# A change to a kernel

A Trainium2 kernel in Tile for eight cores. Each change is traced through the code before it is run; then its result is given, and at the end why.

## The inputs

From the reference program:

~~~python
kernel_name = 'mk_prb_d1_jaxref_r8_17d8d5'
_drawn_inputs = setup_float32
def setup_float32(seed: int=0):
    np.random.seed(seed)
    _w = jnp.asarray
    def _L0_attn_setup():
        import jax, jax.numpy as jnp
        import numpy as np
        D_MODEL = 128
        NUM_HEADS = 16
        D_HEAD = 64
        N_CTX = 256
        BATCH = 4
        NEG_INF = -10000000000.0
        key = jax.random.key(0)
        k1, k2, k3, k4, k5 = jax.random.split(key, 5)
        s = 1.0 / np.sqrt(D_MODEL).astype(np.float32)
        x = jax.random.normal(k1, (BATCH, N_CTX, D_MODEL), dtype=jnp.float32)
        W_K = jax.random.normal(k2, (NUM_HEADS, D_HEAD, D_MODEL), dtype=jnp.float32) * s
        W_Q = jax.random.normal(k3, (NUM_HEADS, D_HEAD, D_MODEL), dtype=jnp.float32) * s
        W_V = jax.random.normal(k4, (NUM_HEADS, D_HEAD, D_MODEL), dtype=jnp.float32) * s
        W_O = jax.random.normal(k5, (D_MODEL, NUM_HEADS * D_HEAD), dtype=jnp.float32) * s
        return {'x': x, 'W_K': W_K, 'W_Q': W_Q, 'W_V': W_V, 'W_O': W_O}
    _L0_attn_in = _L0_attn_setup()
    def _L0_ffn_setup():
        import jax, jax.numpy as jnp
        import numpy as np
        NUM_EXPERTS_TOTAL = 9
        TOP_K = 2
        key = jax.random.key(0)
        k0, k1, k2, k3, k4 = jax.random.split(key, 5)
        B, S, H, I = (2, 256, 128, 352)
        E = NUM_EXPERTS_TOTAL
        x = jax.random.normal(k0, (B, S, H), dtype=jnp.float32)
        Wr = jax.random.normal(k1, (H, E), dtype=jnp.float32) * 0.02
        Wg = jax.random.normal(k2, (E, H, I), dtype=jnp.float32) * 0.02
        Wu = jax.random.normal(k3, (E, H, I), dtype=jnp.float32) * 0.02
        Wd = jax.random.normal(k4, (E, I, H), dtype=jnp.float32) * 0.02
        return {'x': x, 'Wr': Wr, 'Wg': Wg, 'Wu': Wu, 'Wd': Wd}
    _L0_ffn_in = _L0_ffn_setup()
    _d = {'L0_attn_x': _L0_attn_in['x'], 'L0_attn_W_K': _L0_attn_in['W_K'], 'L0_attn_W_Q': _L0_attn_in['W_Q'], 'L0_attn_W_V': _L0_attn_in['W_V'], 'L0_attn_W_O': _L0_attn_in['W_O'], 'L0_ffn_Wr': _L0_ffn_in['Wr'], 'L0_ffn_Wg': _L0_ffn_in['Wg'], 'L0_ffn_Wu': _L0_ffn_in['Wu'], 'L0_ffn_Wd': _L0_ffn_in['Wd']}
    _x0 = _d['L0_attn_x']
    _d['L0_attn_x'] = jax.random.normal(jax.random.fold_in(jax.random.key(0), 1), (2, 1024, 128), dtype=_x0.dtype)
    del _x0
    return _d
def setup_float32(seed=0):
    import zlib
    import numpy as np
    out = dict(_drawn_inputs(seed))
    spreads = {}
    factors = {'L0_ffn_Wr': 8.0, 'L0_ffn_Wg': 8.0, 'L0_ffn_Wu': 8.0, 'L0_ffn_Wd': 8.0}
    for name, (base, spread) in spreads.items():
        noise = np.random.default_rng([zlib.crc32(name.encode()), seed]).standard_normal(out[name].shape)
        drawn = base * np.exp(spread * noise) if base else spread * noise
        out[name] = jnp.asarray(drawn.astype(out[name].dtype))
    for name, factor in factors.items():
        out[name] = (out[name] * factor).astype(out[name].dtype)
    return out
def setup_inputs():
    return {k: jnp.asarray(v).astype(jnp.bfloat16) for k, v in setup_float32(0).items()}
~~~

## The kernel

This version passes the check below.

~~~python
from contextlib import ExitStack
from concourse import bass, mybir
from concourse.libnrt import (
    PhysicalAddress,
    get_dma_mask_from_physical,
    logical_to_physical_core_id,
)
F32 = mybir.dt.float32
BF = mybir.dt.bfloat16
I32 = mybir.dt.int32
U32 = mybir.dt.uint32
AF = mybir.ActivationFunctionType
ALU = mybir.AluOpType
AX = mybir.AxisListType
ET = mybir.EngineType
CORES = 8
GROUP = 4
NE = 9
INTER = 352
N_PRE = 4
LAG = 2
DEPTH = 3
SCORE_BOUND4 = 236.0
def input_shard_spec():
    heads = ("core_b", "hbm")
    return {
        "L0_attn_x": ("core_a", None, None),
        "L0_attn_W_K": (heads, None, None),
        "L0_attn_W_Q": (heads, None, None),
        "L0_attn_W_V": (heads, None, None),
        "L0_attn_W_O": (None, heads),
    }
def _engines(src, dst, want, taken):
    free = get_dma_mask_from_physical(src, dst) & ~taken
    mine = [e for e in range(16) if free >> e & 1][:want]
    assert len(mine) == want
    return sum(1 << e for e in mine)
def _chip(arm):
    rank = arm.logical % CORES
    base = arm.logical - rank
    phys = [
        logical_to_physical_core_id((base + k) % 128, arm.node_id_4, trn_type="TRN2")
        for k in range(CORES)
    ]
    assert phys[rank] == arm.pa.phys
    return rank, phys
def kernel(tc, ins, outs):
    with tc.manual_schedule(engines={ET.PE, ET.Activation, ET.DVE, ET.Pool}):
        _body(tc, ins, outs)
def _body(tc, ins, outs):
    nc = tc.nc
    x, wk, wq, wv, wo = (ins["L0_attn_" + k] for k in ("x", "W_K", "W_Q", "W_V", "W_O"))
    wr, wg, wu, wd = (ins["L0_ffn_" + k] for k in ("Wr", "Wg", "Wu", "Wd"))
    out = outs[0]
    units = [("p", e, None) for e in range(NE)] + [
        ("q", e, e + 1 if e + 1 < NE else None) for e in range(0, NE, 2)
    ]
    cw_d = nc.dram_tensor("cw_d", [NE, 256], BF)
    with (
        tc.sbuf_pool(name="cst", bufs=1) as cst,
        tc.sbuf_pool(name="wrk", bufs=3) as wrk,
        tc.sbuf_pool(name="ptp", bufs=5) as ptp,
        tc.collective(
            replica_groups=[list(range(CORES))],
            shared_outs=[
                (recv := cst.tile([128, GROUP, 256], BF, name="recv"))[:],
                (gath := cst.tile([128, CORES, 256], BF, name="gath"))[:],
            ],
            sems=2,
        ) as cc,
        tc.psum_pool(name="ps_z", bufs=2) as ps_z,
    ):
        phase = ExitStack()
        ps_s = phase.enter_context(tc.psum_pool(name="ps_s", bufs=2))
        ps_m = phase.enter_context(tc.psum_pool(name="ps_m", bufs=2))
        xs = cst.tile([128, 8, 128], BF, name="xs")
        xflat = x[0]
        wqs = cst.tile([128, 2, 128], BF, name="wqs")
        wks = cst.tile([128, 2, 128], BF, name="wks")
        wvs = cst.tile([128, 2, 128], BF, name="wvs")
        wos = cst.tile([128, 256], BF, name="wos")
        def load_x(eng, h):
            eng.dma_start(
                out=xs[:, 4 * h : 4 * h + 4, :],
                in_=xflat[512 * h : 512 * h + 512, :].rearrange("(p t) d -> p t d", p=128),
            )
        def load_w(eng, s, w):
            eng.dma_start(out=s[:], in_=w.rearrange("(i j) h d -> (j h) i d", j=2))
        load_x(nc.sync, 0)
        load_w(nc.scalar, wqs, wq)
        load_w(nc.sync, wks, wk)
        load_x(nc.scalar, 1)
        load_w(nc.sync, wvs, wv)
        nc.sync.dma_start(out=wos[:], in_=wo[:, :])
        pid = nc.sync.partition_id()
        xm = cst.tile([128, 2, 128], BF, name="xm")
        nc.sync.dma_start(
            out=xm[:],
            in_=xflat[bass.ds((pid % GROUP) * 256, 256), :].rearrange("(p t) d -> p t d", p=128),
        )
        wrs = cst.tile([128, NE], BF, name="wrs")
        nc.sync.dma_start(out=wrs[:], in_=wr[:, :])
        wgs = cst.tile([128, NE, INTER], BF, name="wgs")
        nc.sync.dma_start(out=wgs[:], in_=wg.rearrange("e d i -> d e i"))
        wus = cst.tile([128, NE, INTER], BF, name="wus")
        nc.sync.dma_start(out=wus[:], in_=wu.rearrange("e d i -> d e i"))
        wds = cst.tile([128, NE, 3, 128], BF, name="wds")
        nc.sync.dma_start(
            out=wds[:, :, 0:2, :], in_=wd[:, 0:256, :].rearrange("e (p c) h -> p e c h", c=2)
        )
        nc.sync.dma_start(
            out=wds[0:96, :, 2, :], in_=wd[:, 256:352, :].rearrange("e p h -> p e h")
        )
        nc.scalar.preload_act_table_set("natural_log_exp_and_others")
        wtile = cst.tile([128, 512], BF, name="wtile")
        nc.vector.memset(wtile[:], 0.0)
        cwp = cst.tile([128, 2, 128], BF, name="cwp")
        nc.vector.memset(cwp[:], 0.0)
        ident = cst.tile([128, 128], BF, name="ident")
        nc.gpsimd.memset(ident[:], 1.0)
        nc.gpsimd.affine_select(
            out=ident[:], in_=ident[:], pattern=[[1, 128]], compare_op=ALU.is_equal,
            fill=0.0, base=0, channel_multiplier=-1,
        )
        eps = cst.tile([128, 1], F32, name="eps")
        nc.gpsimd.memset(eps[:], 1e-5)
        ones_b = cst.tile([128, 128], BF, name="ones_b")
        nc.gpsimd.memset(ones_b[:], 1.0 / 128.0)
        ones_f = cst.tile([128, 1], F32, name="ones_f")
        nc.gpsimd.memset(ones_f[:], 1.0)
        vaug = cst.tile([128, 8, 4, 65], BF, name="vaug")
        nc.gpsimd.memset(vaug[:, :, :, 64:65], 1.0)
        iota9 = cst.tile([128, NE], F32, name="iota9")
        nc.gpsimd.iota(iota9[:], pattern=[[1, NE]], base=0, channel_multiplier=0,
                       allow_small_or_imprecise_dtypes=True)
        def warm(n, size=512):
            wp = ps_z.tile([128, 512], F32, name="z")
            for _ in range(n):
                nc.tensor.matmul(wp[:, 0:size], lhsT=wtile[:, 0:128], rhs=wtile[:, 0:size], start=True, stop=True)
        wqkT = cst.tile([128, 2, 2, 128], BF, name="wqkT")
        wvoT = cst.tile([128, 2, 2, 128], BF, name="wvoT")
        wvT, woT = wvoT[:, 0], wvoT[:, 1]
        xnT = cst.tile([128, 1024], BF, name="xnT")
        st = cst.tile([128, 10, 6], F32, name="st")
        mv = cst.tile([128, 10, 2], F32, name="mv")
        rstd = cst.tile([128, 10], F32, name="rstd")
        xn = cst.tile([128, 8, 128], BF, name="xn")
        QT = cst.tile([128, 2, 1024], BF, name="QT")
        KT = cst.tile([128, 2, 1024], BF, name="KT")
        def stats(src, k0, k1, base):
            for t in range(k0, k1):
                nc.vector.bn_stats(st[:, t, :], src[:, t - base, :])
        def aggr(k0, k1):
            for t in range(k0, k1):
                nc.vector.bn_aggr(mv[:, t, :], st[:, t, :])
        def inv_std(k0, k1):
            nc.scalar.activation(rstd[:, k0:k1], mv[:, k0:k1, 1], AF.Ln, bias=eps[:])
            nc.scalar.activation(rstd[:, k0:k1], rstd[:, k0:k1], AF.Exp, scale=-0.5)
        def normed(eng, dst, src, k):
            eng.tensor_scalar(
                out=dst, in0=src, scalar1=mv[:, k, 0:1], scalar2=rstd[:, k : k + 1],
                op0=ALU.subtract, op1=ALU.mult,
            )
        def project(h, i, qk, eng, head=0, again=0):
            cols = slice(512 * h, 512 * h + 512)
            pp = ps_m.tile([128, 512], F32, name="m")
            for _ in range(1 + again):
                nc.tensor.matmul(pp[:], lhsT=wqkT[:, qk, i, :], rhs=xnT[:, cols], start=True, stop=True)
            dst = (QT, KT)[qk]
            if head:
                copy(eng, dst[:, i, 512 * h : 512 * h + head], pp[:, 0:head])
            copy(eng, dst[:, i, 512 * h + head : 512 * h + 512], pp[:, head:512])
        def copy(eng, dst, src):
            if eng is nc.scalar:
                eng.copy(dst, src)
            else:
                eng.tensor_copy(dst, src)
        def values(kb, eng, again=0):
            pp = ps_m.tile([128, 2, 256], F32, name="m")
            for u in [0] * again + [0, 1]:
                nc.tensor.matmul(
                    pp[:, u, :], lhsT=xnT[:, 128 * (kb + u) : 128 * (kb + u) + 128],
                    rhs=wvT.rearrange("p a b -> p (a b)"), start=True, stop=True,
                )
            copy(eng, vaug[:, kb : kb + 2, :, 0:64], pp[:].rearrange("p u (h d) -> p u h d", d=64))
        warm(4)
        pw = ps_m.tile([128, 2, 2, 128], F32, name="m")
        for k, w in enumerate((wqs, wks)):
            for i in range(2):
                nc.tensor.matmul(pw[:, k, i, :], lhsT=w[:, i, :], rhs=ident[:], start=True, stop=True)
            if k == 0:
                warm(2, 128)
        mm = ps_s.tile([128, 2, 512], F32, name="s")
        for i in range(2):
            for j in range(2):
                r = slice(64 * j, 64 * j + 64)
                nc.tensor.matmul(mm[:, j, 128 * i : 128 * i + 128], lhsT=wqs[r, i, :], rhs=wks[r, i, :],
                                 start=True, stop=True)
        stats(xs, 0, 4, 0)
        aggr(0, 4)
        inv_std(0, 4)
        nc.scalar.copy(wqkT[:], pw[:])
        mb = cst.tile([128, 2, 256], BF, name="mb")
        nc.scalar.copy(mb[:], mm[:, :, 0:256])
        stats(xs, 4, 7, 0)
        warm(2)
        warm(1, 256)
        pv = ps_m.tile([128, 2, 2, 128], F32, name="m")
        for i in range(2):
            nc.tensor.matmul(pv[:, 0, i, :], lhsT=wvs[:, i, :], rhs=ident[:], start=True, stop=True)
        for i in range(2):
            nc.tensor.matmul(pv[:, 1, i, :], lhsT=wos[:, 128 * i : 128 * i + 128], rhs=ident[:],
                             start=True, stop=True)
        normed(nc.gpsimd, xn[:, 3, :], xs[:, 3, :], 3)
        for t in range(3):
            normed(nc.vector, xn[:, t, :], xs[:, t, :], t)
        stats(xs, 7, 8, 0)
        aggr(4, 8)
        pts = [ps_z.tile([128, 256], F32, name="z") for _ in range(2)]
        for t in range(4):
            for u in range(2):
                nc.tensor.matmul(pts[u][:].rearrange("d (p t) -> d t p", t=4)[:, t, :], lhsT=xn[:, t, :],
                                 rhs=ident[:, 64 * u : 64 * u + 64], start=True, stop=True)
        nc.scalar.copy(xnT[:, 0:256], pts[0][:])
        nc.vector.tensor_copy(xnT[:, 256:512], pts[1][:])
        inv_std(4, 8)
        nc.vector.tensor_copy(wvoT[:], pv[:])
        for t in range(4, 6):
            normed(nc.gpsimd, xn[:, t, :], xs[:, t, :], t)
        project(0, 0, 0, nc.scalar)
        project(0, 0, 1, nc.vector, 128)
        for t in range(6, 8):
            normed(nc.vector, xn[:, t, :], xs[:, t, :], t)
        gg = ps_z.tile([128, 512], F32, name="z")
        for k in range(4):
            m_h = mb[:, k % 2, 128 * (k // 2) : 128 * (k // 2) + 128]
            nc.tensor.matmul(gg[:, 128 * k : 128 * k + 128], lhsT=m_h, rhs=m_h, start=True, stop=True)
        gsb = cst.tile([128, 512], BF, name="gsb")
        nc.scalar.copy(gsb[:], gg[:])
        warm(1)
        zn = cst.tile([128, 8, 256], BF, name="zn")
        zT = cst.tile([128, GROUP, 2, 256], BF, name="zT")
        op = cst.tile([128, GROUP, 2, 128], BF, name="op")
        def m_bank(shape, dtype):
            return ps_m.tile(shape, dtype, name="m")
        def project_a(c, bank=m_bank):
            pt = bank([128, 2, 256], BF)
            for u in range(2):
                for i in range(2):
                    nc.tensor.transpose(pt[:, i, 128 * u : 128 * u + 128],
                                        zn[:, 2 * c + u, 128 * i : 128 * i + 128], ident[:])
            nc.vector.tensor_copy(zT[:, c, :, :], pt[:])
        def project_b(c, bank=m_bank):
            po = bank([128, 2, 128], F32)
            for t in range(2):
                for i in range(2):
                    nc.tensor.matmul(
                        po[:, t, :],
                        lhsT=zT[:, c, i, :].rearrange("h (p t) -> h t p", t=2)[:, t, :],
                        rhs=woT[:, i, :], start=i == 0, stop=i == 1,
                    )
            nc.vector.tensor_copy(op[:, c, :, :], po[:])
        def scores(qg, hp, kb):
            q0 = max(512 * qg, 128 * kb)
            n = 512 * qg + 512 - q0
            sp = ps_s.tile([128, 2, 512], F32, name="s")
            for j in range(2):
                r = slice(64 * j, 64 * j + 64)
                nc.tensor.matmul(sp[:, j, 0:n], lhsT=KT[r, hp, 128 * kb : 128 * kb + 128],
                                 rhs=QT[r, hp, q0 : q0 + n], start=True, stop=True)
            pt = ptp.tile([128, 2, 512], BF, name="pt")
            nc.scalar.activation(pt[:, :, 0:n], sp[:, :, 0:n], AF.Exp, scale=0.125)
            if 128 * kb >= 512 * qg:
                nc.gpsimd.affine_select(
                    out=pt[:, :, 0:128], in_=pt[:, :, 0:128], pattern=[[0, 2], [1, 128]],
                    compare_op=ALU.is_ge, fill=0.0, base=0, channel_multiplier=-1,
                )
            return pt, q0
        zps = {}
        def weigh(qg, hp, kb, pt, q0):
            if kb == 0:
                zps[qg, hp] = [ps_z.tile([128, 2, 2, 65], F32, name="z") for _ in range(2)]
            zp = zps[qg, hp]
            for qt in range(q0 // 128, 4 * qg + 4):
                w = qt - 4 * qg
                for j in range(2):
                    nc.tensor.matmul(
                        zp[w // 2][:, w % 2, j, :],
                        lhsT=pt[:, j, 128 * qt - q0 : 128 * qt - q0 + 128],
                        rhs=vaug[:, kb, 2 * hp + j, :],
                        start=kb == 0 and w % 2 == 0 and j == 0,
                        stop=kb == qt and w % 2 == 1 and j == 1,
                        skip_group_check=True,
                    )
            if kb >= 4 * qg and kb % 2:
                v = kb % 4 // 2
                rs = wrk.tile([128, 2, 2, 1], F32, name="rs")
                nc.vector.reciprocal(rs[:], zp[v][:, :, :, 64:65])
                qt = 4 * qg + 2 * v
                nc.vector.tensor_tensor(
                    out=zn[:, qt : qt + 2, 128 * hp : 128 * hp + 128].rearrange("p a (j d) -> p a j d", d=64),
                    in0=zp[v][:, :, :, 0:64],
                    in1=rs[:].to_broadcast([128, 2, 2, 64]),
                    op=ALU.mult,
                )
        okf = cst.tile([1, 4], F32, name="okf")
        oki = cst.tile([1, 1], I32, name="oki")
        g4 = cst.tile([128, 4], F32, name="g4")
        gsq = cst.tile([128, 512], BF, name="gsq")
        def bound0():
            nc.gpsimd.tensor_tensor(out=gsq[:], in0=gsb[:], in1=gsb[:], op=ALU.mult)
        def bound1():
            nc.vector.tensor_reduce(out=g4[:], in_=gsq[:].rearrange("p (k c) -> p k c", k=4), axis=AX.X, op=ALU.add)
        def bound():
            g1 = ps_m.tile([128, 512], F32, name="m")
            nc.tensor.matmul(g1[0:1, 0:4], lhsT=ones_f[:], rhs=g4[:], start=True, stop=True)
            nc.vector.tensor_scalar(out=okf[:], in0=g1[0:1, 0:4], scalar1=SCORE_BOUND4, scalar2=None, op0=ALU.is_le)
            nc.vector.tensor_reduce(out=oki[:], in_=okf[:], axis=AX.X, op=ALU.min)
        def second_half():
            pt = ps_m.tile([128, 512], F32, name="m")
            for t in range(4):
                nc.tensor.matmul(pt[:].rearrange("d (p t) -> d t p", t=4)[:, t, :], lhsT=xn[:, 4 + t, :], rhs=ident[:],
                             start=True, stop=True)
            nc.vector.tensor_copy(xnT[:, 512:1024], pt[:])
        xmT = cst.tile([128, 2, 128], BF, name="xmT")
        wrh = cst.tile([128, 2, NE], BF, name="wrh")
        wrc = cst.tile([128, NE], F32, name="wrc")
        lg = cst.tile([128, 2, NE], F32, name="lg")
        mx = cst.tile([128, 2, 8], F32, name="mx")
        ix = cst.tile([128, 2, 8], U32, name="ix")
        ixf = cst.tile([128, 2, 2], F32, name="ixf")
        dl = cst.tile([128, 2, 1], F32, name="dl")
        w2 = cst.tile([128, 2, 2], F32, name="w2")
        ex = cst.tile([128, 2, 1], F32, name="ex")
        den = cst.tile([128, 2, 1], F32, name="den")
        cw = cst.tile([128, 2, NE], F32, name="cw")
        c2 = cst.tile([128, 2, NE], F32, name="c2")
        xnm = cst.tile([128, 2, 128], BF, name="xnm")
        xmn = cst.tile([128, 256], BF, name="xmn")
        cwT = cst.tile([128, 256], BF, name="cwT")
        cwb = cst.tile([128, NE, 256], BF, name="cwb")
        xe = cst.tile([128, NE, 256], BF, name="xe")
        def stats_m():
            stats(xm, 8, 10, 8)
            aggr(8, 10)
        def center():
            mu = ps_m.tile([128, NE], F32, name="m")
            nc.tensor.matmul(mu[:], lhsT=ones_b[:], rhs=wrs[:], start=True, stop=True)
            nc.vector.tensor_tensor(out=wrc[:], in0=wrs[:], in1=mu[:], op=ALU.subtract)
        def route0():
            pt = ps_m.tile([128, 2, 128], BF, name="m")
            for t in range(2):
                nc.tensor.transpose(pt[:, t, :], xm[:, t, :], ident[:])
            nc.vector.tensor_copy(wrh[:, 0, :], wrc[:])
            nc.vector.tensor_copy(xmT[:], pt[:])
            nc.vector.tensor_tensor(out=wrh[:, 1, :], in0=wrc[:], in1=wrh[:, 0, :], op=ALU.subtract)
        def route1b():
            for t in range(2):
                normed(nc.gpsimd, xnm[:, t, :], xm[:, t, :], 8 + t)
        def route1():
            lp = ps_m.tile([128, 2, NE], F32, name="m")
            for t in range(2):
                for k in range(2):
                    nc.tensor.matmul(lp[:, t, :], lhsT=xmT[:, t, :], rhs=wrh[:, k, :], start=k == 0, stop=k == 1)
            nc.vector.tensor_copy(lg[:], lp[:])
        def route2():
            for t in range(2):
                nc.vector.max(mx[:, t, :], lg[:, t, :])
            for t in range(2):
                nc.vector.max_index(ix[:, t, :], mx[:, t, :], lg[:, t, :])
            nc.vector.tensor_sub(dl[:], mx[:, :, 1:2], mx[:, :, 0:1])
            nc.vector.tensor_copy(ixf[:], ix[:, :, 0:2])
            nc.vector.tensor_mul(dl[:], dl[:], rstd[:, 8:10].rearrange("p (t o) -> p t o", o=1))
            nc.scalar.activation(ex[:], dl[:], AF.Exp)
        def route2b():
            nc.vector.tensor_scalar(out=den[:], in0=ex[:], scalar1=1.0, scalar2=None, op0=ALU.add)
            nc.vector.reciprocal(w2[:, :, 0:1], den[:])
            nc.vector.tensor_mul(w2[:, :, 1:2], ex[:], w2[:, :, 0:1])
            for t in range(2):
                for k, dst in ((0, cw), (1, c2)):
                    nc.gpsimd.tensor_scalar(out=dst[:, t, :], in0=iota9[:], scalar1=ixf[:, t, k : k + 1],
                                            scalar2=w2[:, t, k : k + 1], op0=ALU.is_equal, op1=ALU.mult)
            nc.gpsimd.tensor_add(cwp[:, :, 0:NE], cw[:], c2[:])
        def route3():
            pt = ps_m.tile([128, 2, 128], BF, name="m")
            for t in range(2):
                nc.tensor.transpose(pt[:, t, :], xnm[:, t, :], ident[:])
            nc.vector.tensor_copy(xmn[:], pt[:].rearrange("p a b -> p (a b)"))
        def route4():
            pt = ps_m.tile([128, 2, 128], BF, name="m")
            for t in range(2):
                nc.tensor.transpose(pt[:, t, :], cwp[:, t, :], ident[:])
            nc.vector.tensor_copy(cwT[0:NE, :], pt[0:NE].rearrange("p a b -> p (a b)"))
            nc.sync.dma_start(out=cw_d[:, :], in_=cwT[0:NE, :])
            nc.sync.dma_start(
                out=cwb[:], in_=cw_d[:, :].rearrange("(o e) t -> o e t", o=1).to_broadcast([128, NE, 256])
            )
        def gated(e0, e1):
            nc.gpsimd.tensor_tensor(
                out=xe[:, e0:e1, :], in0=cwb[:, e0:e1, :],
                in1=xmn[:].rearrange("p (o t) -> p o t", o=1).to_broadcast([128, e1 - e0, 256]), op=ALU.mult,
            )
        def cols(w, e, c):
            if c == 2:
                return w[:, e, 256:352]
            return w[:, e, 0:256].rearrange("d (p c) -> d c p", c=2)[:, c, :]
        def members(unit):
            kind, a, b = unit
            if kind == "p":
                return 128, [(a, 0), (a, 1)]
            return 96, [(a, 2)] + ([(b, 2)] if b is not None else [])
        def first(dst, unit, w, rhs):
            rows, mem = members(unit)
            for k, (e, c) in enumerate(mem):
                nc.tensor.matmul(dst[0:rows, 256 * k : 256 * k + 256], lhsT=cols(w, e, c), rhs=rhs(e),
                                 start=True, stop=True)
            return rows, 256 * len(mem)
        up = {}
        def upward(n_u):
            rows, mem = members(units[n_u])
            pu = ps_m.tile([128, 512], F32, name="m")
            _, n = first(pu, units[n_u], wus, lambda e: xmn[:])
            us = cst.tile([128, 512], BF, name="us%d" % n_u)
            e0, e1 = mem[0][0], mem[-1][0]
            if e0 == e1 and len(mem) == 2:
                g = cwb[0:rows, e0 : e0 + 1, :].to_broadcast([rows, 2, 256])
            else:
                g = cwb[0:rows, e0 : e1 + 1, :]
            nc.vector.tensor_tensor(
                out=us[0:rows, 0:n].rearrange("p (k t) -> p k t", t=256),
                in0=pu[0:rows, 0:n].rearrange("p (k t) -> p k t", t=256), in1=g, op=ALU.mult,
            )
            up[n_u] = us
        S, V = nc.scalar, nc.vector
        fill = {
            0: [lambda: values(0, V, 2), second_half],
            1: [lambda: values(2, S, 1), lambda: project(1, 0, 0, V, 0, 1)],
            2: [stats_m, center],
            3: [lambda: inv_std(8, 10), route0],
            4: [route1, bound0, route1b],
            5: [route2, lambda: project(1, 0, 1, V)],
            6: [route2b, lambda: values(4, V)],
            7: [lambda: values(6, V)],
            8: [lambda: project(0, 1, 0, V), route3],
            9: [lambda: project(0, 1, 1, V)],
            11: [route4],
            12: [lambda: project(1, 1, 0, V)],
            13: [bound1],
            14: [lambda: gated(2, 3)],
            15: [bound, lambda: project(1, 1, 1, V), lambda: gated(3, 4)],
            16: [lambda: project_a(0), lambda: gated(4, 6)],
            17: [lambda: project_b(0), lambda: upward(9), lambda: gated(6, 8)],
            18: [lambda: project_a(1), lambda: upward(10), lambda: gated(8, 9)],
            19: [lambda: project_b(1), lambda: upward(11)],
            20: [lambda: upward(12), lambda: gated(1, 2)],
            21: [lambda: upward(13), lambda: gated(0, 1)],
        }
        steps = [(qg, hp, kb) for hp in range(2) for qg in range(2) for kb in range(4 * qg + 4)]
        live = []
        for k, s in enumerate(steps):
            live.append(s + scores(*s))
            late = len(live) > LAG and 0 < live[0][2] < 4 * live[0][0]
            if late:
                weigh(*live.pop(0))
            for f in fill.get(k - 1, []):
                f()
            if len(live) > LAG:
                weigh(*live.pop(0))
        hid = {}
        order = [9, 10, 11, 12, 2, 3, 13, 4, 5, 6, 7, 8, 0, 1]
        def hidden(n_u, bank):
            unit = units[n_u]
            pg = bank()
            u_ap = up[n_u] if n_u in up else bank()
            rows, n = first(pg, unit, wgs, lambda e: xmn[:])
            if n_u not in up:
                first(u_ap, unit, wus, lambda e: xe[:, e, :])
            gs = wrk.tile([128, 512], BF, name="gs")
            nc.scalar.activation(gs[0:rows, 0:n], pg[0:rows, 0:n], AF.Silu)
            hid[n_u] = rows, n, gs, u_ap
        def mult(n_u):
            rows, n, gs, u_ap = hid[n_u]
            hs = cst.tile([128, 512], BF, name="hs%d" % n_u)
            nc.vector.tensor_tensor(out=hs[0:rows, 0:n], in0=gs[0:rows, 0:n], in1=u_ap[0:rows, 0:n], op=ALU.mult)
            hid[n_u] = hs
        def bank(shape=(128, 512), dtype=F32):
            return ps_g.tile(list(shape), dtype, name="g")
        weigh(*live.pop(0))
        phase.close()
        phase = ExitStack()
        ps_g = phase.enter_context(tc.psum_pool(name="ps_g", bufs=6))
        hidden(order[0], bank)
        weigh(*live.pop(0))
        project_a(2, bank)
        hidden(order[1], bank)
        project_b(2, bank)
        project_a(3, bank)
        mult(order[0])
        hidden(order[2], bank)
        project_b(3, bank)
        hidden(order[3], bank)
        warm(2)
        for k in range(1, N_PRE):
            mult(order[k])
        ok = nc.values_load(oki[0:1, 0:1], min_val=0, max_val=1)
        with tc.If(ok < 1):
            causal = cst.tile([128, 1920], F32, name="causal")
            nc.gpsimd.memset(causal[:], 3.0e38)
            nc.gpsimd.affine_select(
                out=causal[:], in_=causal[:], pattern=[[-1, 1920]], compare_op=ALU.is_ge,
                fill=-3.0e38, base=896, channel_multiplier=1,
            )
            with tc.For_i(0, 8, 1) as qt:
                qc = cst.tile([128, 2, 128], BF, name="qc")
                nc.vector.tensor_copy(qc[:], QT[:, :, bass.ds(qt * 128, 128)])
                for hh in range(4):
                    r = slice(64 * (hh % 2), 64 * (hh % 2) + 64)
                    sc = cst.tile([128, 1024], F32, name="sc")
                    for k0 in range(0, 1024, 512):
                        sp = bank()
                        nc.tensor.matmul(sp[:], lhsT=qc[r, hh // 2, :],
                                         rhs=KT[r, hh // 2, k0 : k0 + 512], start=True, stop=True)
                        nc.vector.tensor_tensor(out=sc[:, k0 : k0 + 512], in0=sp[:],
                                                in1=causal[:, bass.ds(qt * (-128) + (896 + k0), 512)], op=ALU.min)
                    mxr = cst.tile([128, 1], F32, name="mxr")
                    nc.vector.reduce_max(mxr[:], sc[:], axis=AX.X)
                    nc.vector.tensor_scalar(out=sc[:], in0=sc[:], scalar1=mxr[:], scalar2=-3.0e38,
                                            op0=ALU.subtract, op1=ALU.max)
                    pb = cst.tile([128, 1024], BF, name="pb")
                    rsum = cst.tile([128, 1], F32, name="rsum")
                    nc.scalar.activation(pb[:], sc[:], AF.Exp, scale=0.125, accum_out=rsum[:])
                    rin = cst.tile([128, 1], F32, name="rin")
                    nc.vector.reciprocal(rin[:], rsum[:])
                    pT = cst.tile([128, 8, 128], BF, name="pT")
                    tp = bank([128, 8, 128], BF)
                    for kb in range(8):
                        nc.tensor.transpose(tp[:, kb, :], pb[:, 128 * kb : 128 * kb + 128], ident[:])
                    nc.vector.tensor_copy(pT[:], tp[:])
                    zz = ps_z.tile([128, 64], F32, name="z")
                    for kb in range(8):
                        nc.tensor.matmul(zz[:], lhsT=pT[:, kb, :], rhs=vaug[:, kb, hh, 0:64],
                                         start=kb == 0, stop=kb == 7)
                    nc.vector.tensor_scalar(out=zn[:, bass.ds(qt, 1), 64 * hh : 64 * hh + 64],
                                            in0=zz[:].rearrange("p (o d) -> p o d", o=1), scalar1=rin[:],
                                            scalar2=None, op0=ALU.mult)
            for c in range(GROUP):
                project_a(c, bank)
                project_b(c, bank)
            nc.scalar.preload_act_table_set("silu_and_others")
        for arm in tc.SwitchCoreId([ET.Pool], n=512):
            rank, phys = _chip(arm)
            b = rank // GROUP
            taken, sends = 0, []
            for c in range(GROUP):
                dst = phys[GROUP * b + c]
                m = _engines(phys[rank], dst, 4, taken)
                taken |= m
                pa = PhysicalAddress.from_phys(dst)
                sends.append(bass.RemoteDMATransfer(
                    dma_engine_mask=m, srcs=[op[:, c, :, :].rearrange("p t d -> p (t d)")],
                    dsts=[bass.Dst(recv[:, rank % GROUP, :], rid=arm.pa.rid, pnc=pa.pnc, write_sem=cc.sems[0].sem)],
                ))
            cc.remote_dma_fused(sends)
        cc.wait_inc(cc.sems[0], 16, acquire=[recv[:]])
        acc = ps_z.tile([128, 2, 128], F32, name="z")
        racc = cst.tile([128, 2, 128], F32, name="racc")
        rows2 = racc[:].rearrange("p t d -> p (t d)")
        nc.gpsimd.tensor_add(rows2, recv[:, 0, :], recv[:, 1, :])
        nc.gpsimd.tensor_add(rows2, rows2, recv[:, 2, :])
        nc.gpsimd.tensor_add(rows2, rows2, recv[:, 3, :])
        nc.gpsimd.tensor_add(racc[:], racc[:], xm[:])
        def down(idx):
            rows, mem = members(units[order[idx]])
            hs = hid[order[idx]]
            for k, (e, c) in enumerate(mem):
                for t in range(2):
                    nc.tensor.matmul(
                        acc[:, t, :], lhsT=hs[0:rows, 256 * k + 128 * t : 256 * k + 128 * t + 128],
                        rhs=wds[0:rows, e, c, :], start=idx == 0 and k == 0 and t == 0,
                        stop=idx == len(order) - 1 and k == len(mem) - 1, skip_group_check=True,
                    )
        for k in range(N_PRE, len(order)):
            hidden(order[k], bank)
            if k > N_PRE:
                mult(order[k - 1])
            for idx in range(0 if k == N_PRE else k - DEPTH, k - DEPTH + 1):
                down(idx)
        mult(order[-1])
        for k in range(len(order) - DEPTH, len(order)):
            down(k)
        res = cst.tile([128, 256], BF, name="res")
        nc.vector.tensor_tensor(out=res[:].rearrange("p (t d) -> p t d", t=2), in0=acc[:], in1=racc[:], op=ALU.add)
        phase.close()
        for arm in tc.SwitchCoreId([ET.Pool, ET.SP], n=512):
            rank, phys = _chip(arm)
            masks = [get_dma_mask_from_physical(p, phys[0]) for p in phys]
            pa = PhysicalAddress.from_phys(phys[0])
            cc.remote_dma(gath[:, rank, :], res[:], remote_sem=cc.sems[1], pid=pa.pnc,
                          routing_id=arm.pa.rid, dma_engine_mask=masks[rank])
            if rank == 0:
                cc.wait_inc(cc.sems[1], sum(bin(m).count("1") for m in masks), acquire=[gath[:]])
                nc.sync.dma_start(
                    out=out.rearrange("b (c p t) d -> p (b c) (t d)", c=GROUP, t=2), in_=gath[:]
                )
~~~

## The check

Each version is built for the chip and then run in the instruction-level simulator with its race detector on. The run must end, and the outputs must be finite and agree with the reference within bounds. A version can fail by a data race, a semaphore race, a deadlock, NaN or inf, wrong values, a read of memory that it has not written, or a refusal by the build. The simulator fills memory that was never written with NaN and refuses most reads of bytes that still belong to an earlier tile. Tile gives a tile its slot at its first write; tiles of one tag take their slots in the order in which the code first writes them, while other ready work may be reordered; a deadlock over slots is found when the kernel is built.

## Change 1, to the kernel above

~~~diff
--- before.py
+++ after.py
@@ -17,7 +17,7 @@
 GROUP = 4
 NE = 9
 INTER = 352
-N_PRE = 4
+N_PRE = 5
 LAG = 2
 DEPTH = 3
 SCORE_BOUND4 = 236.0
@@ -440,26 +440,26 @@
             4: [route1, bound0, route1b],
             5: [route2, lambda: project(1, 0, 1, V)],
             6: [route2b, lambda: values(4, V)],
-            7: [lambda: values(6, V)],
-            8: [lambda: project(0, 1, 0, V), route3],
-            9: [lambda: project(0, 1, 1, V)],
+            7: [lambda: project(0, 1, 0, V)],
+            8: [lambda: project(0, 1, 1, V)],
+            9: [lambda: values(6, V), route3],
             11: [route4],
             12: [lambda: project(1, 1, 0, V)],
             13: [bound1],
-            14: [lambda: gated(2, 3)],
-            15: [bound, lambda: project(1, 1, 1, V), lambda: gated(3, 4)],
-            16: [lambda: project_a(0), lambda: gated(4, 6)],
-            17: [lambda: project_b(0), lambda: upward(9), lambda: gated(6, 8)],
-            18: [lambda: project_a(1), lambda: upward(10), lambda: gated(8, 9)],
-            19: [lambda: project_b(1), lambda: upward(11)],
-            20: [lambda: upward(12), lambda: gated(1, 2)],
-            21: [lambda: upward(13), lambda: gated(0, 1)],
+            15: [lambda: project(1, 1, 1, V)],
+            16: [lambda: project_a(0), bound, lambda: gated(2, 4)],
+            17: [lambda: project_b(0), lambda: gated(4, 6)],
+            18: [lambda: project_a(1), lambda: gated(6, 8)],
+            19: [lambda: project_b(1), lambda: gated(8, 9)],
+            20: [lambda: upward(9)],
+            21: [lambda: upward(10)],
         }
         steps = [(qg, hp, kb) for hp in range(2) for qg in range(2) for kb in range(4 * qg + 4)]
         live = []
         for k, s in enumerate(steps):
             live.append(s + scores(*s))
-            late = len(live) > LAG and 0 < live[0][2] < 4 * live[0][0]
+            late = len(live) > LAG and (
+                0 < live[0][2] < 4 * live[0][0] or live[0][2] == 4 * live[0][0] + 3)
             if late:
                 weigh(*live.pop(0))
             for f in fill.get(k - 1, []):
@@ -467,7 +467,7 @@
             if len(live) > LAG:
                 weigh(*live.pop(0))
         hid = {}
-        order = [9, 10, 11, 12, 2, 3, 13, 4, 5, 6, 7, 8, 0, 1]
+        order = [9, 10, 2, 3, 4, 5, 11, 6, 7, 12, 8, 13, 0, 1]
         def hidden(n_u, bank):
             unit = units[n_u]
             pg = bank()
@@ -485,23 +485,36 @@
             hid[n_u] = hs
         def bank(shape=(128, 512), dtype=F32):
             return ps_g.tile(list(shape), dtype, name="g")
+        def down(idx):
+            rows, mem = members(units[order[idx]])
+            hs = hid[order[idx]]
+            for k, (e, c) in enumerate(mem):
+                for t in range(2):
+                    nc.tensor.matmul(
+                        acc[:, t, :], lhsT=hs[0:rows, 256 * k + 128 * t : 256 * k + 128 * t + 128],
+                        rhs=wds[0:rows, e, c, :], start=idx == 0 and k == 0 and t == 0,
+                        stop=idx == len(order) - 1 and k == len(mem) - 1, skip_group_check=True,
+                    )
         weigh(*live.pop(0))
         phase.close()
         phase = ExitStack()
         ps_g = phase.enter_context(tc.psum_pool(name="ps_g", bufs=6))
+        project_a(2, bank)
+        weigh(*live.pop(0))
+        gated(0, 2)
         hidden(order[0], bank)
-        weigh(*live.pop(0))
-        project_a(2, bank)
-        hidden(order[1], bank)
         project_b(2, bank)
         project_a(3, bank)
+        hidden(order[1], bank)
         mult(order[0])
-        hidden(order[2], bank)
         project_b(3, bank)
-        hidden(order[3], bank)
-        warm(2)
-        for k in range(1, N_PRE):
-            mult(order[k])
+        acc = ps_z.tile([128, 2, 128], F32, name="z")
+        for k in range(2, N_PRE):
+            hidden(order[k], bank)
+            mult(order[k - 1])
+            if k >= DEPTH:
+                down(k - DEPTH)
+        mult(order[N_PRE - 1])
         ok = nc.values_load(oki[0:1, 0:1], min_val=0, max_val=1)
         with tc.If(ok < 1):
             causal = cst.tile([128, 1920], F32, name="causal")
@@ -536,7 +549,7 @@
                     for kb in range(8):
                         nc.tensor.transpose(tp[:, kb, :], pb[:, 128 * kb : 128 * kb + 128], ident[:])
                     nc.vector.tensor_copy(pT[:], tp[:])
-                    zz = ps_z.tile([128, 64], F32, name="z")
+                    zz = bank([128, 64])
                     for kb in range(8):
                         nc.tensor.matmul(zz[:], lhsT=pT[:, kb, :], rhs=vaug[:, kb, hh, 0:64],
                                          start=kb == 0, stop=kb == 7)
@@ -562,29 +575,17 @@
                 ))
             cc.remote_dma_fused(sends)
         cc.wait_inc(cc.sems[0], 16, acquire=[recv[:]])
-        acc = ps_z.tile([128, 2, 128], F32, name="z")
         racc = cst.tile([128, 2, 128], F32, name="racc")
         rows2 = racc[:].rearrange("p t d -> p (t d)")
         nc.gpsimd.tensor_add(rows2, recv[:, 0, :], recv[:, 1, :])
         nc.gpsimd.tensor_add(rows2, rows2, recv[:, 2, :])
         nc.gpsimd.tensor_add(rows2, rows2, recv[:, 3, :])
         nc.gpsimd.tensor_add(racc[:], racc[:], xm[:])
-        def down(idx):
-            rows, mem = members(units[order[idx]])
-            hs = hid[order[idx]]
-            for k, (e, c) in enumerate(mem):
-                for t in range(2):
-                    nc.tensor.matmul(
-                        acc[:, t, :], lhsT=hs[0:rows, 256 * k + 128 * t : 256 * k + 128 * t + 128],
-                        rhs=wds[0:rows, e, c, :], start=idx == 0 and k == 0 and t == 0,
-                        stop=idx == len(order) - 1 and k == len(mem) - 1, skip_group_check=True,
-                    )
         for k in range(N_PRE, len(order)):
             hidden(order[k], bank)
             if k > N_PRE:
                 mult(order[k - 1])
-            for idx in range(0 if k == N_PRE else k - DEPTH, k - DEPTH + 1):
-                down(idx)
+            down(k - DEPTH)
         mult(order[-1])
         for k in range(len(order) - DEPTH, len(order)):
             down(k)
~~~

### Trace

1. Hunks in order.
   - `N_PRE` goes from 4 to 5.
   - The `fill` table is reordered. `values(6)`, `project(0,1,*)`, `route3` and `bound` (tag m) move. The `gated` calls (xe) are regrouped. `upward` stays only for units 9 and 10.
   - `late` gains a clause for kb == 4*qg+3.
   - `order` changes, and `down` moves up unchanged.
   - The pre-If section is reordered. `warm(2)` goes, `gated(0, 2)` arrives, and `acc` (tag z) is taken before the If with two `down` calls.
   - `zz` in the If moves from tag z to tag g.
   - The later `acc` and the old `down` are removed, and the tail loop calls `down(k - DEPTH)` once per trip.

2. Fill timing. Fill f runs at trip k = f+1. There are 2*(4+8) = 24 steps, so k reaches 23 and the largest usable key is 22. The largest key present is 21, so every entry runs.

3. `late`. At k=5, `live` holds steps 3, 4 and 5. Step 3 has qg=0, kb=3, so the new clause is true and step 3 is weighed before fill 4. The list then has length 2, so the closing `if len(live) > LAG` does not pop again. Steps 11, 15 and 23 are the other candidates. Step 11 goes at k=13 and step 15 at k=17. Step 23 is still in the list when the loop ends. After k=23, steps 0 to 21 are weighed and exactly two remain, which matches the two `weigh(*live.pop(0))` lines below.

4. Does an earlier weigh read unwritten `vaug`? Step 3 needs block 3, written by `values(2)` at k=2. `values(6)` now runs at k=10. Its first reader is step 10 (kb=6), weighed at k=12 after fill 11. Step 11 (kb=7) is weighed at k=13. Step 8 needs block 4 at k=10, and `values(4)` ran at k=7. All writes precede their reads.

5. Are the projections in time?
   - `project(0,1,0)` and `project(0,1,1)` run at k=8 and k=9. hp=1 scores begin at step 12.
   - `project(1,1,0)` runs at k=13, and its first reader is step 16.
   - `project(1,1,1)` runs at k=16. KT columns 512 and up for hp=1 are first read at step 20.

6. Routing. `route3` at k=10 reads `xnm`, written by `route1b` at k=5, and writes `xmn`. The first reader is `gated(2,4)` at k=17. `cwb` comes from `route4` at k=12. `bound1` writes `g4` at k=14 and `bound` reads it at k=17. `oki` is read after the loop.

7. `zn` for the output projection.
   - `project_a(0)` at k=17 needs query tiles 0 and 1 for hp=1, written by weigh of step 13. That ran at k=15.
   - `project_a(1)` at k=19 needs step 15, weighed at k=17.
   - `project_a(2)` now precedes the last weigh. It reads `zn` 4 and 5, whose hp=1 half is written at kb=5, step 21, already weighed at k=23.
   - `project_a(3)` reads tiles 6 and 7 from step 23 and comes after `weigh(*live.pop(0))`.

8. Do units without `upward` have inputs? Units 11, 12 and 13 now take the branch `first(u_ap, unit, wus, lambda e: xe[:, e, :])`. They read xe 4..5, 6..7 and 8. `gated(4,6)`, `(6,8)` and `(8,9)` write these, and `gated(2,4)` serves units 2 and 3. Experts 0 and 1 come from `gated(0, 2)`, read by units 0 and 1 at the end of `order`. Units 9 and 10 have `us9` and `us10`. The nine experts are covered once each. Gating the input instead of the output is equivalent, because the up projection is linear and the gate is per token. The widths agree: 96 rows and 512 columns (256 for unit 13). `mult` has a single PSUM input on VectorE, and `gated` is all SBUF on GpSimd, so PSUM access rules hold.

9. `order` holds 9,10,2,3,4,5,11,6,7,12,8,13,0,1, which is all 14 units without repetition. Before the If, k=2 does hidden(2) and mult(1); k=3 does hidden(3), mult(2), down(0); k=4 does hidden(4), mult(3), down(1); then mult(4). Afterwards k=5 does hidden(5) and down(2), with no mult since k > 5 is false. k=6 does mult(5) and down(3). k=13 does mult(12) and down(10). Then come mult(13) and down 11, 12, 13. Each `down` runs once and follows its `mult`.

10. Slots of tag g, six banks. project_a(2) takes 0, hidden(9) takes 1, project_b(2) takes 2, project_a(3) takes 3, hidden(10) takes 4, project_b(3) takes 5. Unit 2 then takes 0 and 1, unit 3 takes 2 and 3, unit 4 takes 4 and 5. The earlier holders have their VectorE or ScalarE readers issued before. k=5 reuses 0 and 1 after the If, and mult(2), mult(3) and mult(4) are all issued before it. At k=8 the pair 0 and 1 needs mult(5), issued at k=6. No reader stands behind its blocked writer. `gs` has three slots and at most two unconsumed tiles, so it closes as well.

11. Slots of tag z. zps for (qg 1, hp 1) holds both. Its first tile is last read by step 21's normalisation and the second by step 23's. Both are issued before `acc` is first written in down(0). Nothing later writes a z tile: `warm(2)` is gone and `zz` uses `bank([128, 64])`. The suspicion that the If would wait on a z slot, or overwrite the running `acc`, is closed by that line.

12. Does accumulation survive the If? The first matmul of down(0) starts the group at t=0. t=1 then finds its bits clear and overwrites. The Trainium skill's PSUM page says that `first_mm` clears only the bank it targets on the written quadrants. Matmuls in the If target g banks, so the bits of `acc` stay set, whichever way the branch goes. `down` keeps `start=idx == 0 ...`, so no second start occurs. M is 128, so no partial quadrant arises.

13. If body: all g tiles taken before it are consumed by mult(4), so `sp`, `tp` and `zz` have banks free. `zz` is a [128, 64] fp32 tile within one bank, with its reader following each round. The body rewrites `zn` and `op` and leaves `hs` tiles alone. After a taken branch, `silu_and_others` is loaded again, and every later activation is Silu.

14. The pool switch: weigh(23) after `phase.close()` uses only `ptp`, `ps_z`, `vaug` and `zn`. The first ps_g tile, written by project_a(2), may wait for the last Exp or for unit 10's up-multiply. Both are issued earlier and need nothing later. PSUM totals 2+6 banks. SBUF shrinks by three `us` tiles.

15. Remote sends, waits and the final gather are untouched. No wait was attached to the removed lines except tile dependencies, which follow the moved ones. The riskiest new access is `acc` accumulating across the conditional. It is closed by `zz = bank([128, 64])` and the single start in `down`. No fault was found, so the version is forecast to pass.

Verdict before the run: it passes the check (chance of passing: 90 in 100).

### Result

The version passed the check.

## Why change 1 passed

A near version deadlocked:

~~~text
concourse.bass_interp.DeadlockException: Deadlock detected!
Tile z_875 (needed by I-829, BassTileConditionalBlock from kernel.py::519) is waiting for a slot of tag 'z' (without tag= or offset=, a tile's tag is its name) of pool 'ps_z' (bufs=2); only 1 of that tag's slots is held (by z_774), but this control-flow block can't start until as many are free as its body uses.
If the tiles on a line above must be live at the same time, raise bufs= for their tag or give some of them another tag.
Core 0, ins I-1042, BassTileSwitchBlock from kernel.py::563 deadlocked waiting for instruction I-1004, InstTensorCopy from kernel.py::262 to complete in instruction I-1042
[cut]
~~~

From that version to this one:

~~~diff
--- before.py
+++ after.py
@@ -550,5 +550,5 @@
                         nc.tensor.transpose(tp[:, kb, :], pb[:, 128 * kb : 128 * kb + 128], ident[:])
                     nc.vector.tensor_copy(pT[:], tp[:])
-                    zz = ps_z.tile([128, 64], F32, name="z")
+                    zz = bank([128, 64])
                     for kb in range(8):
                         nc.tensor.matmul(zz[:], lhsT=pT[:, kb, :], rhs=vaug[:, kb, hh, 0:64],
~~~

The easiest place to break is the new life of `acc`. It takes a z slot before the If, in `down(0)` and `down(1)`, and stays live through `down(13)` at the end, so one of the two `ps_z` slots is held across `with tc.If(ok < 1)`. What keeps this right is `zz = bank([128, 64])`: the body then needs no z slot. The g banks it uses are free to claim, because every g tile issued before the If has its last reader there, the last being `mult(order[N_PRE - 1])`.

The near version differs only in `zz = ps_z.tile([128, 64], F32, name="z")`. Its message says the block "can't start until as many are free as its body uses", with one slot held by z_774, which is likely `acc`. The body rotates `zz` over the tag, so it likely asks for both slots. `acc` is released only after the last `down` matmuls and the add into `res`, all of which follow the If, so the block never starts. The send Switch then waits for I-1004, likely the copy to `op` in the `project_b` of that block. The rule comes from the message. Tile found the cycle at build, so no program existed.

The first kernel could keep `zz` in z because `acc` was first written after the If.

On a chip. No chip run of this version is shown, and a pass in the simulator leaves that open.

The trace in hindsight. The forecast was right. Step 11 decided it, with step 13: nothing writes another z tile after `acc`, since `zz` now comes from `bank` as a g tile, and the g tiles before the If are consumed. One detail is false: step 14 says that `weigh` after `phase.close()` uses only `ptp`, `ps_z`, `vaug` and `zn`, but it also takes `rs` from `wrk`. That pool stays open, so the forecast does not change. The other steps hold. The recount gives 24 steps with two left for the calls after the loop, 14 units in `order`, `down(0)` and `down(1)` before the If, `down(2)` on the first tail trip, and six g banks in turn. The pass settles the slot doubts of steps 10, 11 and 14 for the build. Steps 12 and 13 speak of the taken branch; whether the check's inputs take it is not printed, so its values are not run as far as shown. The message adds one rule that step 11 only touched: a control-flow block can't start until as many slots of a tag are free as its body uses, apart from those that the body's own tiles already hold.

To carry over. When a change makes a tile live across a Tile control-flow block that does not use it, count the slots of its tag that the body uses, even in a branch that may never be taken, and check that as many are free, or already held by the body's own tiles, besides the one held.
